# Moving the effective LoRA-B products from the end of the first attention block to the end of the second, with the loads, evictions, peaks and waits that go with them

A Trainium2 kernel in raw Bass, reviewed for correctness before it was run.

## The reference

~~~python
import numpy as np
import jax
import jax.numpy as jnp
def _softmax(x, axis=-1):
    return jax.nn.softmax(x, axis=axis)
def _gelu(x):
    return jax.nn.gelu(x, approximate=True)
def _silu(x):
    return jax.nn.silu(x)
def _sigmoid(x):
    return jax.nn.sigmoid(x)
def _layernorm(x, axis=-1, eps=1e-05):
    m = jnp.mean(x, axis=axis, keepdims=True)
    v = jnp.var(x, axis=axis, keepdims=True)
    return (x - m) / jnp.sqrt(v + eps)
def _scatter_add(tgt, idx, src, axis=0):
    return tgt.at[idx].add(src)
def _segment_sum(src, seg, n):
    return jax.ops.segment_sum(src, seg, n)
kernel_name = 'mk_xattn_ffn_d1_seqx_r2_a8d380'
def setup_inputs(seed: int=0):
    np.random.seed(seed)
    _w = jnp.asarray
    def _rec_inputs():
        import jax
        import jax.numpy as jnp
        _rk = jax.random.key(seed)
        x = -0.000125 + 0.9999 * jax.random.normal(jax.random.fold_in(_rk, 1), (2, 1024, 2048), jnp.float32)
        _lenS = 1024 - jax.random.randint(jax.random.fold_in(_rk, 7), (2,), 0, max(1, 1024 // 4) + 1, jnp.int32)
        _lenS2 = 2048 - jax.random.randint(jax.random.fold_in(_rk, 8), (2,), 0, max(1, 2048 // 4) + 1, jnp.int32)
        _ctx_4096P = jax.random.normal(jax.random.fold_in(_rk, 11), (2, 16, 2048), jnp.float32)
        _ctx_4096c = jax.random.dirichlet(jax.random.fold_in(_rk, 511), 0.3 * jnp.ones((16,), jnp.float32), (2, 2048))
        _ctx_4096t = jnp.einsum('bsk,bkd->bsd', _ctx_4096c, _ctx_4096P)
        _ctx_4096t = _ctx_4096t * jax.lax.rsqrt(jnp.mean(jnp.square(_ctx_4096t)) + 1e-12) * 0.953939
        ctx_4096 = -5.72187e-05 + 0.999849 * (_ctx_4096t + 0.3 * jax.random.normal(jax.random.fold_in(_rk, 611), (2, 2048, 2048), jnp.float32))
        return (x, ctx_4096)
    x, ctx_4096 = _rec_inputs()
    def _L0_xattn_setup():
        import jax, jax.numpy as jnp
        import numpy as np
        QMIN = 0.0
        QMAX = 255.0
        def fake_quant(x, scale, zp):
            s = scale.reshape(())
            z = zp.reshape(())
            q = jnp.clip(jnp.round(x / s + z), QMIN, QMAX)
            return (q - z) * s
        key = jax.random.key(seed)
        k1, k2 = jax.random.split(key)
        B, M, K, N = (4, 1024, 2048, 2048)
        x1 = jax.random.normal(k1, (B, M, K), dtype=jnp.float32)
        x2 = jax.random.normal(k2, (B, K, N), dtype=jnp.float32)
        x1_scale = jnp.full((1,), 8.0 / 255.0, dtype=jnp.float32)
        x1_zp = jnp.full((1,), 128.0, dtype=jnp.float32)
        x2_scale = jnp.full((1,), 8.0 / 255.0, dtype=jnp.float32)
        x2_zp = jnp.full((1,), 128.0, dtype=jnp.float32)
        return {'x1': x1, 'x2': x2, 'x1_scale': x1_scale, 'x1_zp': x1_zp, 'x2_scale': x2_scale, 'x2_zp': x2_zp}
    _L0_xattn_all = _L0_xattn_setup()
    _L0_xattn_in = {k: v for k, v in _L0_xattn_all.items() if k in ('x1_scale', 'x1_zp', 'x2_scale', 'x2_zp')}
    del _L0_xattn_all
    def _L0_ffn_setup():
        import jax, jax.numpy as jnp
        import numpy as np
        B, T, D_IN, D_OUT = (8, 1024, 2048, 2048)
        N_LORAS, RANK = (16, 32)
        SCALING = 1.0
        key = jax.random.key(seed)
        ks = jax.random.split(key, 8)
        std = 1.0 / D_IN ** 0.5
        x = jax.random.normal(ks[0], (B, T, D_IN), dtype=jnp.float32)
        idx = jax.random.randint(ks[1], (B,), 0, N_LORAS)
        gate = jax.nn.one_hot(idx, N_LORAS, dtype=jnp.float32)
        kernel = jax.random.normal(ks[2], (D_IN, D_OUT), dtype=jnp.float32) * std
        bias = jnp.zeros((D_OUT,), dtype=jnp.float32)
        lora_A = jax.random.normal(ks[3], (N_LORAS, RANK, D_IN), dtype=jnp.float32) * std
        lora_B = jax.random.normal(ks[4], (N_LORAS, D_OUT, RANK), dtype=jnp.float32) * 0.01
        lora_A_shared = jax.random.normal(ks[5], (RANK, D_IN), dtype=jnp.float32) * std
        lora_B_shared = jax.random.normal(ks[6], (D_OUT, RANK), dtype=jnp.float32) * 0.01
        return {'x': x, 'gate': gate, 'kernel': kernel, 'bias': bias, 'lora_A': lora_A, 'lora_B': lora_B, 'lora_A_shared': lora_A_shared, 'lora_B_shared': lora_B_shared}
    _L0_ffn_all = _L0_ffn_setup()
    _L0_ffn_in = {k: v for k, v in _L0_ffn_all.items() if k in ('gate', 'kernel', 'bias', 'lora_A', 'lora_B', 'lora_A_shared', 'lora_B_shared')}
    del _L0_ffn_all
    return {'x': x, 'ctx_4096': ctx_4096, 'L0_xattn_x1_scale': _L0_xattn_in['x1_scale'], 'L0_xattn_x1_zp': _L0_xattn_in['x1_zp'], 'L0_xattn_x2_scale': _L0_xattn_in['x2_scale'], 'L0_xattn_x2_zp': _L0_xattn_in['x2_zp'], 'L0_ffn_gate': _L0_ffn_in['gate'], 'L0_ffn_kernel': _L0_ffn_in['kernel'], 'L0_ffn_bias': _L0_ffn_in['bias'], 'L0_ffn_lora_A': _L0_ffn_in['lora_A'], 'L0_ffn_lora_B': _L0_ffn_in['lora_B'], 'L0_ffn_lora_A_shared': _L0_ffn_in['lora_A_shared'], 'L0_ffn_lora_B_shared': _L0_ffn_in['lora_B_shared']}
def reference(x, ctx_4096, L0_xattn_x1_scale, L0_xattn_x1_zp, L0_xattn_x2_scale, L0_xattn_x2_zp, L0_ffn_gate, L0_ffn_kernel, L0_ffn_bias, L0_ffn_lora_A, L0_ffn_lora_B, L0_ffn_lora_A_shared, L0_ffn_lora_B_shared):
    import jax
    import jax.numpy as jnp
    def _L0_xattn_ref(x1, x2, x1_scale, x1_zp, x2_scale, x2_zp):
        import jax, jax.numpy as jnp
        import numpy as np
        QMIN = 0.0
        QMAX = 255.0
        def fake_quant(x, scale, zp):
            s = scale.reshape(())
            z = zp.reshape(())
            q = jnp.clip(jnp.round(x / s + z), QMIN, QMAX)
            return (q - z) * s
        q1 = fake_quant(x1, x1_scale, x1_zp)
        q2 = fake_quant(x2, x2_scale, x2_zp)
        return jnp.matmul(q1, q2)
    def _L0_ffn_ref(x, gate, kernel, bias, lora_A, lora_B, lora_A_shared, lora_B_shared):
        import jax, jax.numpy as jnp
        import numpy as np
        B, T, D_IN, D_OUT = (8, 1024, 2048, 2048)
        N_LORAS, RANK = (16, 32)
        SCALING = 1.0
        base_out = jnp.matmul(x, kernel) + bias
        b = gate.shape[0]
        x_flat = x.reshape(b, -1, x.shape[-1])
        A_eff = jnp.einsum('bn,nri->bri', gate, lora_A)
        B_eff = jnp.einsum('bn,nor->bor', gate, lora_B)
        Ax = jnp.einsum('bri,bti->btr', A_eff, x_flat)
        delta_flat = jnp.einsum('bor,btr->bto', B_eff, Ax)
        Ax_s = jnp.einsum('ri,bti->btr', lora_A_shared, x_flat)
        delta_flat = delta_flat + jnp.einsum('or,btr->bto', lora_B_shared, Ax_s)
        delta = delta_flat.reshape(x.shape[:-1] + (kernel.shape[-1],))
        return base_out + (SCALING * delta).astype(base_out.dtype)
    x = x + _L0_xattn_ref(_layernorm(x, axis=-1), ctx_4096, L0_xattn_x1_scale, L0_xattn_x1_zp, L0_xattn_x2_scale, L0_xattn_x2_zp)
    x = x + _L0_ffn_ref(_layernorm(x, axis=-1), L0_ffn_gate, L0_ffn_kernel, L0_ffn_bias, L0_ffn_lora_A, L0_ffn_lora_B, L0_ffn_lora_A_shared, L0_ffn_lora_B_shared)
    return x
_drawn_inputs = setup_inputs
def setup_inputs(seed=0):
    import zlib
    import numpy as np
    out = dict(_drawn_inputs(seed))
    spreads = {'L0_ffn_bias': (0.0, 2.0)}
    factors = {'L0_ffn_gate': 8.0,
     'L0_ffn_lora_A': 8.0,
     'L0_ffn_lora_B': 8.0,
     'L0_ffn_lora_A_shared': 29.247,
     'L0_ffn_lora_B_shared': 29.643,
     'L0_ffn_kernel': 8.0}
    for name, (base, spread) in spreads.items():
        noise = np.random.default_rng([zlib.crc32(name.encode()), seed]).standard_normal(out[name].shape)
        drawn = base * np.exp(spread * noise) if base else spread * noise
        out[name] = jnp.asarray(drawn.astype(out[name].dtype))
    for name, factor in factors.items():
        out[name] = (out[name] * factor).astype(out[name].dtype)
    return out
~~~

## The kernel before

This version passed the check below.

Parts that the change does not touch are left out, as marked.

~~~python
from contextlib import ExitStack
import concourse.bass as bass
from concourse import mybir
F32 = mybir.dt.float32
F16 = mybir.dt.float16
BF16 = mybir.dt.bfloat16
I32 = mybir.dt.int32
I16 = mybir.dt.int16
ALU = mybir.AluOpType
ACT = mybir.ActivationFunctionType
AX = mybir.AxisListType
RED = bass.bass_isa.ReduceOp
P = 128
ROUND = 1.5 * 2.0 ** 23
CENTRE = 127.0
ONES = 2.0 ** 5
COL_SCALE = 2.0 ** -16
EPS = 1e-5
Y_SCALE = 2.0 ** 9
A_TOP = 2.0 ** 3
P_SCALE = 2.0 ** -9
W_TOP = 2.0 ** 13
TINY = 2.0 ** -40
EXPONENT = 0x7F800000
def build(nc, x, ctx_in, par, w, bias, lora_a, lora_b, lora_as, lora_bs, out):
    NBATCH, TOK, D = x.shape
    KT = D // P
    TILES = TOK // P
    NW = 512
    NBLK = D // NW
    NG = 4
    GU = KT // NG
    NGATE = par.shape[1] - 4
    RANK = lora_bs.shape[0]
    NQ = lora_a.shape[2]
    GPB = NGATE // NBATCH
    GT = TOK // GPB
    TPG = GT // P
    RQ = RANK // NQ
    GQ = RQ * NGATE
    R2 = 2 * RANK
    ag_scratch = nc.dram_tensor("ag_scratch", (RANK, NGATE, D), F32, kind="Internal").ap()
    a_scratch = nc.dram_tensor("a_scratch", (NGATE, 2 * R2, D), F16, kind="Internal").ap()
    ag_rows = ag_scratch.rearrange("(q h r) g i -> (h r g) q i", h=2, q=NQ // 2)
    q_scratch = nc.dram_tensor("q_scratch", (TILES, P, D), BF16, kind="Internal").ap()
    bg_scratch = nc.dram_tensor("bg_scratch", (RANK, NGATE, D), F32, kind="Internal").ap()
# ... lines 47 to 52 left out
    with ExitStack() as es:
        def sb(name, shape, dt):
            return es.enter_context(nc.sbuf_tensor(name, shape, dt))
        def sem(name):
            return es.enter_context(nc.semaphore(name))
# ... lines 58 to 70 left out
        psum = es.enter_context(nc.psum_tensor("psum", [P, 8, NW], F32))
# ... lines 72 to 85 left out
        KC = KT // NBLK
# ... lines 87 to 92 left out
        PT = TILES // 2
# ... lines 94 to 120 left out
        def col(i):
            return sc[:, i:i + 1]
        (SP0, SP1, SP2, SP3, IS1, IS2, S12, D1F, D2S, KD, T0, T1, MX_A, MX_W, MX_B, PW_A, PW_W, PW_B,
         SA, ISA, SS, RSTD, ROUND_BACK, VEPS, ROOT, D1, ONE) = [col(i) for i in range(27)]
        RC = sc[:, 30:38]
        RSUM0 = 38
        RSUM = sc[:, RSUM0:RSUM0 + TILES]
        MV = sc[:, 46:48]
        WMX = sc[:, 48:48 + NG]
# ... lines 130 to 132 left out
        BMX = sc[:, 60:60 + NBLK + 1]
# ... lines 134 to 136 left out
        AMX = sc[:, 112:112 + 4]
        NEG_HALF = sc[:, 104:106]
# ... lines 139 to 142 left out
        SUMS = TILES - 3
# ... lines 144 to 148 left out
        psum_full = sem("psum_full")
        evicted = sem("evicted")
        x_in = [sem(f"x_in{n}") for n in range(TILES)]
        res_in = [sem(f"res_in{n}") for n in range(NBLK)]
# ... lines 153 to 189 left out
        pa_full = sem("pa_full")
        pa_act = sem("pa_act")
        pa_dve = sem("pa_dve")
        a_peaks = sem("a_peaks")
        ag_dram = [sem(f"ag_dram{n}") for n in range(NBLK)]
# ... lines 195 to 203 left out
        peaks = sem("peaks")
        be_full = sem("be_full")
        bg_dram = [sem(f"bg_dram{n}") for n in range(NBLK)]
        scales = sem("scales")
# ... lines 208 to 224 left out
        MAXED = 2
# ... lines 226 to 264 left out
        CB = TILES - 1
        ax_bank = [TILES - 1, TILES - 2, 0, 1]
        LNB = 3
        LNL = LNB * (NBLK - 2)
        saved_by = [LNB - LNB // 2, LNB // 2]
        SAVED = [(NBLK - 2) * n + (TILES - LNL) // 2 for n in saved_by]
# ... lines 271 to 274 left out
        BLOCK_IN = MAXED // 2 + NG // 2 + 4
        block = es.enter_context(nc.Block())
        @block.sync
        def _(sp):
# ... lines 279 to 290 left out
            def turn_y(b, t):
                turn_high(b, t)
                turn_low(b, t)
            def load_ctx(b, j, gs):
                for g in gs:
                    i = grp1(b, j, g)
                    if j or g >= 2:
                        sp.wait_ge(act_conv, act1(b, j, g) - 1)
                    if b == 0 and j == 1 and g < 2:
                        sp.wait_ge(act_conv, g + 1)
                    elif b:
                        sp.wait_ge(converted, i - 1)
                    sp.dma_start(stage[:, i % 2, :, :], ctx_v[b, j, g]).then_inc(stage_in[i % 2], 16)
            def load_lora_b(c):
                sp.wait_ge(pa_full, 2 * c + 2)
                sp.dma_start(lb_slot(c), lora_b[c]).then_inc(lb_in[c], 16)
            def load_gates(b):
                if b == 0:
                    for n in range(NBLK):
                        sp.wait_ge(ag_dram[n], 16)
                    sp.wait_ge(be_full, 6)
                else:
                    sp.wait_ge(base_done, NBLK * TILES)
                for g in range(GPB):
                    sp.dma_start(a_rows[g * RANK:(g + 1) * RANK, :], ag_scratch[:, b * GPB + g, :]).then_inc(ag_in, 16)
            def load_first_w(g):
                if g < 2:
                    sp.wait_ge(be_full, 2 + 2 * g)
                else:
                    sp.wait_ge(w_peaks, g - 1)
                sp.dma_start(w_first(g), w_v[0, g].rearrange("p u n -> p (u n)")).then_inc(w_in[g % 2], 16)
            sp.wait_ge(x_in[1], 16)
            load_ctx(0, 0, [0, 1])
            for t in range(PT, TILES):
                turn_q(t)
            load_ctx(0, 1, [0, 1])
            sp.wait_ge(q_rows, SUMS)
            sp.dma_start(ash, lora_as.rearrange("r (a i) -> (r a) i", a=P // RANK)).then_inc(sh_in, 16)
            sp.dma_start(bsh, lora_bs.rearrange("r (a o) -> (r a) o", a=P // RANK)).then_inc(bsh_in, 16)
            load_lora_b(0)
            load_lora_b(1)
            load_ctx(0, 1, [2])
            load_lora_b(2)
            load_lora_b(3)
            load_ctx(0, 1, [3])
            sp.wait_ge(be_full, 8)
            load_ctx(0, 2, [0, 1])
            load_gates(0)
            load_ctx(0, 2, [2, 3])
            load_first_w(0)
            load_first_w(1)
            load_ctx(0, 3, [0, 1])
            load_first_w(2)
            load_ctx(0, 3, [2])
            load_first_w(3)
            load_ctx(0, 3, [3])
            def turn_next(b, t):
                if t < 2:
                    sp.wait_ge(turned[t % 2], turns1(b, t) - 16)
                else:
                    sp.wait_ge(turned[t % 2], turns1(b, t - 2))
                sp.wait_ge(base_done, TILES * blk2(b, 0) - TILES + t + 1)
                sp.dma_start_transpose(lhs_q[:, :, t * P:(t + 1) * P], q_scratch[t]).then_inc(turned[t % 2], 16)
            def ctx_block(b, j):
                for g in range(NG):
                    sp.wait_ge(act_conv, j * NG + (act1(b, 0, g) - 1))
                    h = grp1(b, 0, g) % 2
                    sp.dma_start(stage[:, h, :, :], ctx_v[b][bass.ds(j, 1), g].rearrange("a p u n -> p (a u) n")).then_inc(
                        stage_in[h], 16)
            def load_w(b, j, g, index):
                src = w_v[j, g] if isinstance(j, int) else w_v[bass.ds(j, 1), g].rearrange("a p u n -> p (a u) n")
# ... lines 362 to 396 left out
            for b in range(NBATCH):
                if b:
                    load_ctx(b, 0, [0, 1])
                    for t in range(5):
                        turn_next(b, t)
                    load_ctx(b, 0, [2])
                    turn_next(b, 5)
                    load_ctx(b, 0, [3])
                    turn_next(b, 6)
                    turn_next(b, 7)
                    load_ctx(b, 1, [0, 1])
                    load_gates(b)
                    load_ctx(b, 1, [2, 3])
                    with sp.Fori(2, NBLK) as j:
                        ctx_block(b, j)
                w_block(b, 0)
                sp.wait_ge(a_dram, a_saved(b))
# ... lines 414 to 441 left out
        def _(pool):
# ... lines 443 to 478 left out
            def store_a_part(c):
                pool.wait_ge(pa_act, c + 1)
                pool.wait_ge(pa_dve, c + 1)
                pool.dma_start(ag_rows[:, :, c * NW:(c + 1) * NW],
                               a_part[c].rearrange("p (q i) -> p q i", q=NQ // 2)).then_inc(ag_dram[c], 16)
            def load_next_x(b, t):
                pool.wait_ge(q_rows, t + SUMS * b)
                pool.sem_inc(go, 1)
                pool.dma_start(xn[:, :], x_tile[b][bass.ds(t, 1), :, :].rearrange("a p d -> p (a d)")).then_inc(x_in[0], 16)
            def largest(n, src, dst):
                pool.wait_ge(red_in, n)
                pool.partition_all_reduce(dst, src, P, RED.max).then_inc(red_out, 1)
# ... lines 491 to 511 left out
                if reg:
                    pool.wait_ge(biased, bb * TILES)
                    pool.sem_inc(go, 1)
                else:
                    if b:
                        pool.wait_ge(with_col, NBLK * TILES)
                    pool.wait_ge(psum_full, (blk(b, 0, NBLK - 1) + 1) * TILES)
                pool.dma_start(bias_sb[:, :], bias_row[:, bass.ds(j * NW, NW)].to_broadcast([P, NW])).then_inc(bias_in, 16)
                pool.wait_ge(bias_in, (bb + 1) * 16)
                for t in range(TILES):
                    if not reg:
                        pool.wait_ge(with_row, b * TILES + t + 1)
                    v = x2[:, t, bass.ds(j * NW, NW)]
                    pool.tensor_tensor(v, v, bias_sb[:, :], ALU.add).then_inc(biased, 1)
            def store(b, j, bk, tiles=range(TILES)):
                for t in tiles:
                    pool.wait_ge(evicted, bk * TILES + t + 1)
                    pool.sem_inc(go, 1)
                    pool.dma_start(out_v[b][:, t, bass.ds(j, 1), :].rearrange("p a n -> p (a n)"),
                                   x2[:, t, bass.ds(j * NW, NW)]).then_inc(stored, 16)
            bias_row = bias.rearrange("(a n) -> a n", a=1)
            for b in range(NBATCH):
                if b == 0:
                    for c in range(NBLK):
                        store_a_part(c)
                    for c in range(NBLK):
                        pool.wait_ge(be_act, c + 1)
                        pool.wait_ge(be_dve, c + 1)
                        pool.dma_start(bg_rows[:, :, c * NW:(c + 1) * NW],
                                       b_part[c].rearrange("p (q o) -> p q o", q=NQ // 2)).then_inc(bg_dram[c], 16)
                    largest(1, MX_A, PW_A)
                    largest(2, MX_B, PW_B)
                    store_shared()
                    store_a(b)
                    largest(3, MX_W, PW_W)
                else:
                    add_column(b, 0)
                    load_residual(b, NBLK - 1)
                    add_column(b, 1)
                    store_a(b)
                    add_column(b, 2)
                    add_column(b, 3)
                add_bias(b, 0, blk2(b, 0), False)
                if b == 0:
                    largest(4, MX_W, PW_W)
                store(b, 0, blk(b, 1, 0))
                if b + 1 < NBATCH:
                    pool.wait_ge(y_lo, TILES * (b + 1))
                with pool.Fori(1, NBLK - 1) as j:
                    if b + 1 < NBATCH:
                        load_next_x(b + 1, LNB * (j - 1))
                    add_bias(b, j, j + blk2(b, 0), True)
                    if b + 1 < NBATCH:
                        for i in range(1, LNB):
                            load_next_x(b + 1, LNB * (j - 1) + i)
                    if b == 0:
# ... lines 568 to 580 left out
                for t in range(TILES):
                    pool.wait_ge(evicted, blk(b, 1, NBLK - 1) * TILES + t + 1)
                    pool.dma_start(out_v[b][:, t, NBLK - 1, :], x2[:, t, (NBLK - 1) * NW:D]).then_inc(stored, 16)
            pool.wait_ge(stored, 16 * NBATCH * NBLK * TILES)
        @block.scalar
        def _(act):
# ... lines 587 to 625 left out
            def conv_ctx(b, j, g, n_in):
# ... lines 627 to 630 left out
                if b == 0 and j == 1 and g >= 2:
                    act.wait_ge(head_act, g - 1)
                elif b == 0 and j == 1:
                    act.wait_ge(q_turned[6 + g], 16)
                    act.wait_ge(dve_rows, 2 + g)
# ... lines 636 to 669 left out
            def ctx_freed(b, j, g):
# ... lines 671 to 674 left out
                return base_done, TILES * blk2(b, 0)
            def ctx_block(b, j, gs=range(NG)):
                for g in gs:
                    conv_ctx(b, j, g, in_ctx(b, j, g))
# ... lines 679 to 695 left out
            def a_eff_out(c):
                act.wait_ge(pa_full, 2 * c + 1)
                if c < 2:
                    act.wait_ge(q_rows, SUMS)
                    act.wait_ge(dve_rows, 1)
                    act.wait_ge(q_turned[4 + c], 16)
                act.activation(a_part[c][:, 0:NW], psum[:, 2 * c, :], ACT.Copy).then_inc(pa_act, 1)
            def shared_hi():
                act.wait_ge(a_scale, 1)
# ... lines 705 to 707 left out
            def rows_hi(b):
                act.wait_ge(be_full, 8)
                act.wait_ge(ag_in, 16 * GPB * (b + 1))
                act.activation(a_f16[:, 0, :], a_rows, ACT.Copy, scale=SA).then_inc(a_hi, 1)
            def b_eff_out(c):
                act.wait_ge(be_full, 2 * c + 1)
                act.wait_ge(ag_dram[c], 16)
                act.wait_ge(a_peaks, c + 1)
# ... lines 716 to 720 left out
            turn_out(0, range(2))
            ctx_block(0, 0, [0])
            turn_out(1, range(2))
            ctx_block(0, 0, [1])
            relu_rows(2)
            relu_rows(3)
# ... lines 727 to 731 left out
                relu_rows(t)
            for b in range(NBATCH):
                def column(j):
                    n = b * NBLK + j
                    act.wait_ge(csum_full, n + 1)
                    if b and j < 2:
                        act.wait_ge(biased, b * NBLK * TILES)
                    if b == 0:
                        act.activation(col_parts[:, j % 2, :], psum[:, CB, :], ACT.Copy, scale=D1).then_inc(col_hi, 1)
                    else:
                        if j:
                            act.wait_ge(with_col, j * TILES)
                        act.activation(bias_sb[:, :], psum[:, CB, :], ACT.Copy, scale=D1F).then_inc(col_row, 1)
                def row_term(t):
                    act.wait_ge(rows_ready, b + 1)
                    act.activation(x2[:, t, :], x2[:, t, :], ACT.Identity, bias=RC[:, t:t + 1]).then_inc(with_row, 1)
                if b == 0:
                    act.wait_ge(gmat_in, 1)
                    column(0)
                    for t in range(SUMS):
                        sum_rows(t)
                    for c in range(NBLK):
                        a_eff_out(c)
                        if c < 2:
                            ctx_block(b, 1, [c])
                    ctx_block(b, 1, [2])
                    for c in range(NBLK):
                        if c == NBLK - 1:
                            ctx_block(b, 1, [3])
                        b_eff_out(c)
                    column(1)
                else:
                    ctx_block(b, 1, [0])
                    column(0)
                    ctx_block(b, 1, [1, 2, 3])
                for j in range(1, NBLK):
                    if j < NBLK - 1:
                        ctx_block(b, j + 1, [0])
                    if b or j > 1:
                        column(j)
                    if j < NBLK - 1:
                        ctx_block(b, j + 1, [1])
                    if j == 1:
                        if b == 0:
                            shared_hi()
                        rows_hi(b)
                    if j < NBLK - 1:
                        ctx_block(b, j + 1, [2, 3])
                def norm2_rows(t):
                    split_hi(b, t)
                    if t + 1 < TILES:
                        root(b, 1, t + 1)
                    row_term(t)
                root(b, 1, 0)
                split_hi(b, 0)
                root(b, 1, 1)
                w_groups(b, 0, [0, 1])
                split_hi(b, 1)
                root(b, 1, 2)
                w_groups(b, 0, [2, 3])
                split_hi(b, 2)
                root(b, 1, 3)
                row_term(0)
                row_term(1)
                row_term(2)
                norm2_rows(3)
                product_p(b, 0)
                b_groups(b, 0)
                for t in (4, 5, 6):
                    norm2_rows(t)
                product_p(b, 1)
                norm2_rows(7)
                product_p(b, 2)
                product_p(b, 3)
# ... lines 806 to 815 left out
                if b + 1 < NBATCH:
                    for t in range(LNL, TILES):
                        quantise_next(b + 1, t, t % 2, turns1(b + 1, t % 2) - 32)
                    ctx_block(b + 1, 0)
        @block.tensor
        def _(pe):
            def bank_free(k, t):
                if not (isinstance(k, int) and k == 0):
                    pe.wait_ge(evicted, (k - 1) * TILES + t + 1)
            def group1(j, t, g, by_pe=False):
                for u in range(GU):
                    k = g * GU + u
                    last = pe.matmul(psum[:, t, :], lhs_q[:, k, t * P:(t + 1) * P], ring_q[:, g, j % 2, u, :],
                                     start=(k == 0), stop=(k == KT - 1 and not by_pe))
                if g == NG - 1 and not by_pe:
                    last.then_inc(psum_full, 1)
                elif g < NG - 1 and t == TILES - 1:
                    last.then_inc(ring_free, 1)
            def ring_ready(b, j, g):
                if b == 0 and j == 0 and g >= 2:
                    pe.wait_ge(head_conv, g - 1)
                else:
                    pe.wait_ge(converted, grp1(b, j, g) + 1)
            def column_sum(b, j):
                n = b * NBLK + j
                if n:
                    pe.wait_ge(summed, n)
                    bank_free(blk(b, 0, j), CB)
                    if n == 1:
                        pe.wait_ge(be_dve, NBLK)
                    pe.matmul(psum[:, CB, :], ones[:, :], qfold[:, n % 2, :], start=True, stop=True).then_inc(csum_full, 1)
                else:
                    pe.wait_ge(pats, 5)
                    for g in range(NG):
                        for u in range(GU):
                            last = pe.matmul(psum[:, CB, :], ones_b[:, :], ring_q[:, g, 0, u, :],
                                             start=(g == 0 and u == 0), stop=(g == NG - 1 and u == GU - 1))
                    last.then_inc(csum_full, 1)
            def column_term(j, tiles):
                pe.wait_ge(col_ready, j + 1)
                for t in tiles:
                    pe.matmul(psum[:, t, :], ones[:, :], col_parts[:, j % 2, :], start=False, stop=True).then_inc(psum_full, 1)
            def tile_start(b, j, t):
                if j == 0:
                    if b:
                        pe.wait_ge(turned[t % 2], turns1(b, t))
                    else:
                        if t < PT:
                            pe.wait_ge(turn_low, t + 1)
                            pe.wait_ge(turn_high, t + 1)
                        else:
                            pe.wait_ge(q_turned[t], 16)
                bank_free(blk(b, 0, j), t)
                if t == CB and b:
                    pe.wait_ge(col_row, j + 1)
                if b == 0 and j == 1:
                    pe.wait_ge(be_dve if t % 2 else be_act, t // 2 + 1)
            def a_effective(n):
                c = n // 2
                pe.wait_ge(gmat_in, 1)
                if n % 2 == 0:
                    pe.wait_ge(la_in[c], 16)
                pe.wait_ge(evicted, n + 1)
                for h in range(2):
                    last = pe.matmul(psum[:, n, :], g_pad[:, (1 - h) * GQ:(3 - h) * GQ], la_slot(c)[:, 2 * (n % 2) + h, :],
                                     start=(h == 0), stop=(h == 1))
                last.then_inc(pa_full, 1)
            def b_effective(n):
                c = n // 2
                if n % 2 == 0:
                    pe.wait_ge(lb_in[c], 16)
                pe.wait_ge(pa_dve if n % 2 else pa_act, c + 1)
                for h in range(2):
                    last = pe.matmul(psum[:, n, :], g_pad[:, (1 - h) * GQ:(3 - h) * GQ], lb_slot(c)[:, 2 * (n % 2) + h, :],
                                     start=(h == 0), stop=(h == 1))
                last.then_inc(be_full, 1)
            def turn(t):
                if t == 0:
                    pe.wait_ge(ident_ready, 1)
                pe.wait_ge(rounded, t + 1)
                for h in range(2):
                    if t:
                        pe.wait_ge(turn_high if h else turn_low, t)
                    for k in range(KT // 2):
                        kk = h * KT // 2 + k
                        last = pe.matmul(turn_bank(h)[:, k, :], q_slots[t][:, kk * P:(kk + 1) * P], ident_b,
                                         start=True, stop=True)
                    last.then_inc(turn_full, 1)
            def first_block():
                turn(0)
                turn(1)
                for g in range(2):
                    ring_ready(0, 0, g)
                    for t in range(2):
                        if g == 0:
                            tile_start(0, 0, t)
                        group1(0, t, g, True)
                turn(2)
                turn(3)
                for t in range(2, PT):
                    tile_start(0, 0, t)
                    for g in range(2):
                        group1(0, t, g, True)
                for g in range(2, NG):
                    ring_ready(0, 0, g)
                    for t in range(PT):
                        group1(0, t, g, True)
                column_sum(0, 0)
                pe.wait_ge(pats, 6)
                for t in range(PT, TILES):
                    tile_start(0, 0, t)
                    for g in range(NG):
                        group1(0, t, g, True)
                    column_term(0, range(t + 1) if t == PT else [t])
                for n in range(8):
                    a_effective(n)
                for n in range(8):
                    b_effective(n)
            def first_by_tile(b, j):
                tail = 2 if j == NBLK - 1 else 0
                for t in range(TILES - tail):
                    tile_start(b, j, t)
                    for g in range(NG):
                        if t == 0:
                            ring_ready(b, j, g)
                        group1(j, t, g, b == 0)
                    if t == (0 if j else 2):
                        column_sum(b, j)
                    first = 1 if tail else TILES // 2 - 1
                    if b == 0 and t >= first:
                        column_term(j, range(t + 1) if t == first else [t])
                if tail:
                    for t in range(TILES - tail, TILES):
                        tile_start(b, j, t)
                    for g in range(NG):
                        for t in range(TILES - tail, TILES):
                            group1(j, t, g, b == 0)
                    if b == 0:
                        column_term(j, range(TILES - tail, TILES))
            def base(b, t, j, k, gi):
                bank_free(k, t)
                for g in range(NG):
                    if t == 0:
# ... lines 959 to 976 left out
            def base_group(t, g):
# ... lines 978 to 983 left out
                    last = pe.matmul(psum[:, t, :], lo, ring[:, g, 0, u, :], start=False, stop=False)
                if g == NG - 1:
                    last.then_inc(base_done, 1)
                elif t == TILES - 1:
                    last.then_inc(ring_free, 1)
            def delta(t):
                g, c = t // TPG, t % TPG * P
                pe.matmul(psum[:, t, :], p_st[:, g, 0, c:c + P], b_st[:, g, :], start=False, stop=False)
                pe.matmul(psum[:, t, :], p_st[:, g, 1, c:c + P], b_st[:, g, :], start=False,
                          stop=True).then_inc(psum_full, 1)
            def lora_in(b, g):
                bank = ax_bank[g]
                pe.wait_ge(a_in, 16 * (b * GPB + g + 1))
                k = blk(b, 1, 0)
                pe.wait_ge(evicted, (k - 1) * TILES + bank + 1 if g < 2 else k * TILES + bank + 1)
                for kk in range(KT):
                    for h in range(2):
                        last = pe.matmul(psum[:, bank, 0:GT], a_st[:, kk, :], lhs[:, h, kk, g * GT:(g + 1) * GT],
                                         start=(kk == 0 and h == 0), stop=(kk == KT - 1 and h == 1))
                last.then_inc(ax_done, 1)
            for b in range(NBATCH):
                if b == 0:
                    first_block()
                for j in range(0 if b else 1, NBLK):
                    first_by_tile(b, j)
                k = blk(b, 1, 0)
                def high_in(t):
                    pe.wait_ge(turned[0], turns2(b, t, 0))
                def low_in(t):
                    pe.wait_ge(turned[1], turns2(b, t, 1))
                def tile_in(t):
                    high_in(t)
                    low_in(t)
                def base0_pair():
                    tile_in(0)
                    bank_free(k, 0)
                    pe.wait_ge(converted, grp_w(b, 0, 0) + 1)
                    base_group(0, 0)
                    high_in(1)
                    bank_free(k, 1)
                    high_group(1, 0)
                    pe.wait_ge(converted, grp_w(b, 0, 1) + 1)
                    base_group(0, 1)
                    low_in(1)
                    low_group(1, 0)
                    base_group(1, 1)
                    for g in range(2, NG):
                        pe.wait_ge(converted, grp_w(b, 0, g) + 1)
                        for t in range(2):
                            base_group(t, g)
                def base0(t):
# ... lines 1035 to 1073 left out
        def _(dve):
# ... lines 1075 to 1202 left out
            def evict1(b, j, t):
# ... lines 1204 to 1207 left out
                dve.scalar_tensor_tensor(out=v, in0=psum[:, t, :], scalar=S12, in1=v,
                                         op0=ALU.mult, op1=ALU.add).then_inc(evicted, 1)
            def early_stats2(b, t):
                dve.wait_ge(evicted, blk(b, 0, NBLK - 2) * TILES + t + 1)
                for c in range(NBLK - 1):
                    dve.bn_stats(stats[:, t % 2, c, :], x2[:, t, c * NW:(c + 1) * NW])
            def late_stats2(b, t, first=NBLK - 1):
                dve.wait_ge(evicted, blk(b, 0, NBLK - 1) * TILES + t + 1)
                for c in range(first, NBLK):
                    last = dve.bn_stats(stats[:, t % 2, c, :], x2[:, t, c * NW:(c + 1) * NW])
# ... lines 1218 to 1234 left out
            def evict2(b, j, t):
# ... lines 1236 to 1239 left out
                dve.scalar_tensor_tensor(out=v, in0=psum[:, t, :], scalar=of_block(INVS0, j), in1=v,
                                         op0=ALU.mult, op1=ALU.add).then_inc(evicted, 1)
            def product_p(b, g):
                n = b * GPB + g
# ... lines 1244 to 1249 left out
                last.then_inc(p_sum, 1)
                dve.wait_ge(p_sum, n + 1)
                dve.wait_ge(p_hi, n + 1)
                dve.scalar_tensor_tensor(out=p_st[:, g, 1, :], in0=psum[:, bank, GT:2 * GT],
                                         scalar=P_SCALE, in1=p_st[:, g, 0, :],
                                         op0=ALU.mult, op1=ALU.subtract).then_inc(p_ready, 1)
            def power_of_two(dst, src):
                then(dve.tensor_scalar(T0, src, TINY, None, ALU.max))
                then(dve.tensor_scalar(dst.bitcast(I32), T0.bitcast(I32), EXPONENT, None, ALU.bitwise_and))
            def evict_and_convert(b, j):
                if b == 0 and j == 0:
                    for t in range(TILES):
                        evict1(b, j, t)
                    copy_a(0)
                    ctx_group(b, j + 1, 0)
                    copy_a(1)
                    ctx_group(b, j + 1, 1)
                    copy_a(2)
                    copy_a(3)
                    row_terms(b)
                    peak_a(0)
                    peak_a(1)
                    peak_a(2)
                    ctx_group(b, j + 1, 2)
                    peak_a(3)
                    for c in range(NBLK - 1):
                        copy_b(c)
                    ctx_group(b, j + 1, 3)
                    copy_b(NBLK - 1)
                    return
                if j == 0:
                    row_terms(b)
                ctx_group(b, j + 1, 0)
                if b == 0:
                    column_low(j)
                ctx_group(b, j + 1, 1)
                if b == 0 and j == 1:
                    power_a()
                if b == 0 and j == 2:
                    max_of_first_w(1)
                for t in range(4):
                    evict1(b, j, t)
                if j == 1:
                    if b == 0:
                        shared_low()
                    rows_low(b)
                ctx_group(b, j + 1, 2)
                for t in range(4, 6):
                    evict1(b, j, t)
                ctx_group(b, j + 1, 3)
                for t in range(6, TILES):
                    evict1(b, j, t)
            def peak_a(c):
                dve.wait_ge(pa_act, c + 1)
                dve.wait_ge(pa_dve, c + 1)
                dve.tensor_reduce(AMX[:, c:c + 1], a_part[c], AX.X, ALU.max, apply_absolute_value=True).then_inc(a_peaks, 1)
            def peaks_a():
                dve.wait_ge(sh_in, 16)
                then(dve.tensor_reduce(MX_A, ash, AX.X, ALU.max, apply_absolute_value=True))
                dve.wait_ge(a_peaks, NBLK)
                then(dve.tensor_reduce(T0, AMX, AX.X, ALU.max))
                dve.tensor_tensor(MX_A, MX_A, T0, ALU.max).then_inc(red_in, 1)
            def copy_a(c):
                dve.wait_ge(pa_full, 2 * c + 2)
                if c < 2:
                    dve.wait_ge(q_rows, SUMS)
                    dve.wait_ge(q_turned[4 + c], 16)
                dve.tensor_copy(a_part[c][:, NW:2 * NW], psum[:, 2 * c + 1, :]).then_inc(pa_dve, 1)
            def copy_b(c):
                dve.wait_ge(be_full, 2 * c + 2)
                dve.wait_ge(ag_dram[c], 16)
                dve.tensor_copy(b_part[c][:, NW:2 * NW], psum[:, 2 * c + 1, :]).then_inc(be_dve, 1)
# ... lines 1322 to 1333 left out
            def power_a():
                dve.wait_ge(red_out, 1)
                power_of_two(PW_A, PW_A)
                then(dve.reciprocal(SA, PW_A))
                then(dve.tensor_scalar(SA, SA, A_TOP, None, ALU.mult))
                dve.reciprocal(ISA, SA).then_inc(a_scale, 1)
# ... lines 1340 to 1376 left out
            SCALE_STEPS = 7
# ... lines 1378 to 1413 left out
            turn_out(2)
            stats1(5, range(2, NBLK))
            variance([4, 5])
            head_group(2)
            turn_out(3)
            scale_rows([4, 5], 3)
            head_group(3)
            stats1(6, range(2))
            round1(4)
            stats1(6, range(2, NBLK))
            round1(5)
            stats1(7)
            variance([6, 7])
            scale_rows([6, 7], 4)
            round1(6)
            round1(7)
            column_low(0)
            for t in range(SUMS, TILES):
                sum_rows(t)
            LAP = 6 * LNB + SCALE_STEPS
            for b in range(NBATCH):
                for j in range(NBLK - 1):
                    evict_and_convert(b, j)
                    if b == 0 and j == 0:
                        peaks_a()
                        peaks_b()
                    if b == 0 and j == 1:
                        max_of_first_w(0)
                    if b == 0 and j == 2:
                        max_of_first_w(2)
                j = NBLK - 1
                if b == 0:
                    column_low(j)
                    max_of_first_w(3)
                    all_of_w(0)
                    power_b()
                early_stats2(b, 0)
                evict1(b, j, 0)
                late_stats2(b, 0)
                if b == 0:
                    product_scale(0)
                early_stats2(b, 1)
                norm2(b, 0)
                evict1(b, j, 1)
                late_stats2(b, 1)
                low2(b, 0)
                evict1(b, j, 2)
                norm2(b, 1)
                evict1(b, j, 3)
                w_group(b, 0, 0)
                low2(b, 1)
                w_group(b, 0, 1)
# ... lines 1466 to 1542 left out
_INS = (("x", "x"), ("ctx_in", "ctx_4096"),
# ... lines 1544 to 1546 left out
def kernel(**inputs):
# ... lines 1548 to 1558 left out
    for short, name in _INS:
        if short == "par":
            small = [_np.asarray(inputs[n]).reshape(1) for n in name]
            a = _np.concatenate([_np.tile(_np.concatenate(small), (128, 1)),
# ... lines 1563 to 1567 left out
        args[short] = nc.dram_tensor(f"in_{short}", a.shape, _mybir.dt.from_np(a.dtype), kind="ExternalInput").ap()
    shape = tuple(arrays["in_x"].shape)
    args["out"] = nc.dram_tensor("out", shape, _mybir.dt.float32, kind="ExternalOutput").ap()
# ... lines 1571 to 1573 left out
~~~

## The change

The change takes the gate-weighted LoRA-B matmuls (`b_effective`) out of the crowded tail of context block 0 and runs them after block 1, so that block 1's matmuls start sooner. ACT and DVE evict the B products after converting block 2's context, and the shared and gate-row scaling for batch 0 moves one block later. SP loads all of block 1's context before the LoRA-B slabs and no longer waits for all eight B products before it starts on block 2. Pool reduces A's peak ahead of the B stores, because DVE needs that scale in block 1.

~~~diff
--- before.py
+++ after.py
@@ -326,15 +326,11 @@
             load_ctx(0, 1, [0, 1])
             sp.wait_ge(q_rows, SUMS)
             sp.dma_start(ash, lora_as.rearrange("r (a i) -> (r a) i", a=P // RANK)).then_inc(sh_in, 16)
             sp.dma_start(bsh, lora_bs.rearrange("r (a o) -> (r a) o", a=P // RANK)).then_inc(bsh_in, 16)
-            load_lora_b(0)
-            load_lora_b(1)
-            load_ctx(0, 1, [2])
-            load_lora_b(2)
-            load_lora_b(3)
-            load_ctx(0, 1, [3])
-            sp.wait_ge(be_full, 8)
+            load_ctx(0, 1, [2, 3])
+            for c in range(NBLK):
+                load_lora_b(c)
             load_ctx(0, 2, [0, 1])
             load_gates(0)
             load_ctx(0, 2, [2, 3])
             load_first_w(0)
@@ -533,14 +529,14 @@
             for b in range(NBATCH):
                 if b == 0:
                     for c in range(NBLK):
                         store_a_part(c)
+                    largest(1, MX_A, PW_A)
                     for c in range(NBLK):
                         pool.wait_ge(be_act, c + 1)
                         pool.wait_ge(be_dve, c + 1)
                         pool.dma_start(bg_rows[:, :, c * NW:(c + 1) * NW],
                                        b_part[c].rearrange("p (q o) -> p q o", q=NQ // 2)).then_inc(bg_dram[c], 16)
-                    largest(1, MX_A, PW_A)
                     largest(2, MX_B, PW_B)
                     store_shared()
                     store_a(b)
                     largest(3, MX_W, PW_W)
@@ -753,13 +749,9 @@
                     for c in range(NBLK):
                         a_eff_out(c)
                         if c < 2:
                             ctx_block(b, 1, [c])
-                    ctx_block(b, 1, [2])
-                    for c in range(NBLK):
-                        if c == NBLK - 1:
-                            ctx_block(b, 1, [3])
-                        b_eff_out(c)
+                    ctx_block(b, 1, [2, 3])
                     column(1)
                 else:
                     ctx_block(b, 1, [0])
                     column(0)
@@ -770,14 +762,17 @@
                     if b or j > 1:
                         column(j)
                     if j < NBLK - 1:
                         ctx_block(b, j + 1, [1])
-                    if j == 1:
+                    if j == 2 - b:
                         if b == 0:
                             shared_hi()
                         rows_hi(b)
                     if j < NBLK - 1:
                         ctx_block(b, j + 1, [2, 3])
+                    if b == 0 and j == 1:
+                        for c in range(NBLK):
+                            b_eff_out(c)
                 def norm2_rows(t):
                     split_hi(b, t)
                     if t + 1 < TILES:
                         root(b, 1, t + 1)
@@ -841,8 +836,10 @@
                 if n:
                     pe.wait_ge(summed, n)
                     bank_free(blk(b, 0, j), CB)
                     if n == 1:
+                        pe.wait_ge(pa_dve, NBLK)
+                    elif n == 2:
                         pe.wait_ge(be_dve, NBLK)
                     pe.matmul(psum[:, CB, :], ones[:, :], qfold[:, n % 2, :], start=True, stop=True).then_inc(csum_full, 1)
                 else:
                     pe.wait_ge(pats, 5)
@@ -868,8 +865,10 @@
                 bank_free(blk(b, 0, j), t)
                 if t == CB and b:
                     pe.wait_ge(col_row, j + 1)
                 if b == 0 and j == 1:
+                    pe.wait_ge(pa_dve if t % 2 else pa_act, t // 2 + 1)
+                if b == 0 and j == 2:
                     pe.wait_ge(be_dve if t % 2 else be_act, t // 2 + 1)
             def a_effective(n):
                 c = n // 2
                 pe.wait_ge(gmat_in, 1)
@@ -883,9 +882,9 @@
             def b_effective(n):
                 c = n // 2
                 if n % 2 == 0:
                     pe.wait_ge(lb_in[c], 16)
-                pe.wait_ge(pa_dve if n % 2 else pa_act, c + 1)
+                pe.wait_ge(evicted, TILES + n + 1)
                 for h in range(2):
                     last = pe.matmul(psum[:, n, :], g_pad[:, (1 - h) * GQ:(3 - h) * GQ], lb_slot(c)[:, 2 * (n % 2) + h, :],
                                      start=(h == 0), stop=(h == 1))
                 last.then_inc(be_full, 1)
@@ -928,10 +927,8 @@
                         group1(0, t, g, True)
                     column_term(0, range(t + 1) if t == PT else [t])
                 for n in range(8):
                     a_effective(n)
-                for n in range(8):
-                    b_effective(n)
             def first_by_tile(b, j):
                 tail = 2 if j == NBLK - 1 else 0
                 for t in range(TILES - tail):
                     tile_start(b, j, t)
@@ -1005,8 +1002,11 @@
                 if b == 0:
                     first_block()
                 for j in range(0 if b else 1, NBLK):
                     first_by_tile(b, j)
+                    if b == 0 and j == 1:
+                        for n in range(8):
+                            b_effective(n)
                 k = blk(b, 1, 0)
                 def high_in(t):
                     pe.wait_ge(turned[0], turns2(b, t, 0))
                 def low_in(t):
@@ -1271,12 +1271,9 @@
                     peak_a(1)
                     peak_a(2)
                     ctx_group(b, j + 1, 2)
                     peak_a(3)
-                    for c in range(NBLK - 1):
-                        copy_b(c)
                     ctx_group(b, j + 1, 3)
-                    copy_b(NBLK - 1)
                     return
                 if j == 0:
                     row_terms(b)
                 ctx_group(b, j + 1, 0)
@@ -1288,9 +1285,9 @@
                 if b == 0 and j == 2:
                     max_of_first_w(1)
                 for t in range(4):
                     evict1(b, j, t)
-                if j == 1:
+                if j == 2 - b:
                     if b == 0:
                         shared_low()
                     rows_low(b)
                 ctx_group(b, j + 1, 2)
@@ -1435,10 +1432,12 @@
                 for j in range(NBLK - 1):
                     evict_and_convert(b, j)
                     if b == 0 and j == 0:
                         peaks_a()
+                    if b == 0 and j == 1:
+                        for c in range(NBLK):
+                            copy_b(c)
                         peaks_b()
-                    if b == 0 and j == 1:
                         max_of_first_w(0)
                     if b == 0 and j == 2:
                         max_of_first_w(2)
                 j = NBLK - 1
~~~

## The check

The check is the build for the chip, then a run in the instruction-level simulator with its race detector on. The run must end, and the outputs must be finite and agree with the reference within bounds. The ways it can end:

A. it passes
B. a data race: two accesses to the same memory (SBUF, PSUM or DRAM) that nothing orders, a PSUM bank conflict among them
C. a semaphore race: a wait that different increments can meet, or an increment or clear that is not ordered with a wait and can change what the wait sees
D. deadlock or hang: instructions wait on each other for ever, whether the build finds the cycle, the simulator stops, or the run times out
E. NaN or inf turns up in an output or on the way
F. wrong values: finite, but they differ from the reference by more than the check allows
G. a read of memory that was never written or still holds another tile's data, or an access out of bounds
H. the build refuses the kernel: no space, an operand or instruction that the hardware rules do not allow, or a check of the builder such as low-precision accumulation
I. the chip stops the program with an error

## The review, before the run

Constants: TILES = 8, NBLK = 4, NG = 4. `evicted` is 8 after block 0, and tile t of block 1 raises it to 9 + t.

**Queue order, batch 0 (highest risk).** The new wait in `b_effective` is `pe.wait_ge(evicted, TILES + n + 1)`, so product n needs `evict1(0, 1, n)`. `be_full` rises by one per product.

- SP: after the LoRA-B slabs its list now has `load_ctx(0, 2, [0, 1])`, `load_gates(0)`, `load_ctx(0, 2, [2, 3])`. `load_gates(0)` is unchanged and holds `sp.wait_ge(be_full, 6)`. Products 0 to 5 must finish before SP fetches groups 2 and 3 of block 2.
- PE: product 4 waits for `evicted` >= 13 and product 5 for >= 14. Those are `evict1(0, 1, 4)` and `evict1(0, 1, 5)`.
- DVE: `evict_and_convert(0, 1)` runs groups 0 and 1 of block 2, then `for t in range(4): evict1(b, j, t)`, then `ctx_group(b, j + 1, 2)`, and only then `for t in range(4, 6)`. `evicted` stands at 12 when DVE reaches group 2.
- ACT: it runs `ctx_block(0, 2, [0])`, `[1]`, then `[2, 3]`. Group 2 needs its stage load, which SP has not issued.

The body of DVE's `ctx_group` is not shown. It has to consume group (0, 2, 2), which nobody has loaded, whether it reads the stage or ACT's result.

The cycle is closed. SP waits for `be_full` 6, which stops at 4. PE waits for `evicted` 13, which stops at 12. DVE waits for conversion of group (0, 2, 2). ACT waits for that stage load, which sits behind SP's wait. Pool waits in its B-store loop for `be_act`/`be_dve`, which come still later on ACT and DVE. Nothing outside this ring raises any of these semaphores.

The old version had no such cycle. Its B products waited only on `pa_act`/`pa_dve` and `lb_in`, and all came before block 1's matmuls. The old `be_full` 8 and 6 waits therefore depended on no block 2 load.

**Does anything break earlier?**

- PSUM banks 0–7, A products: even banks are read by ACT (`pa_act`) and odd by DVE (`pa_dve`). Block 1's `tile_start` now waits `pa_dve if t % 2 else pa_act` at `t // 2 + 1`, which is right for each bank.
- Bank CB = 7: `column_sum(0, 1)` waits for `pa_dve` >= 4, so the last odd bank has been read. Block 1's tile 7 follows the `col_ready` wait in `column_term` at t = 3.
- B products into bank n: ordered after that tile's eviction. Block 2 waits on `be_dve`/`be_act`, and `column_sum` with n == 2 waits for `be_dve` >= 4.
- LoRA slots: `load_lora_b(c)` still waits for `pa_full` >= 2c + 2. `load_ctx(0, 1, [2, 3])` depends on earlier ACT groups, and those need A products but no B product, so this part advances.
- Stage halves: the dropped `be_full` 8 wait did not protect them. The old order already loaded stage group (0, 1, 3) while B slabs were live.
- `power_a` needs `red_out` >= 1. Moving `largest(1, ...)` before the B stores closes that possible cycle, because `peaks_a` still runs after block 0.
- `a_part`/`b_part` reuse: `b_eff_out` and `copy_b` keep the `ag_dram` wait, ACT keeps `a_peaks`, and DVE waits for `a_peaks` >= 4 in `peaks_a`, ahead of `copy_b`.
- `rows_hi`/`rows_low` use `j == 2 - b`, so batch 1 keeps j = 1 and batch 0 uses j = 2 on both engines.
- Formulas, dtypes and shapes are unchanged, so numerics offer no new fault.

The place that deserves the least trust is `load_gates(0)` between the two halves of block 2's context load. Loading groups 2 and 3 before it would remove this edge: DVE could then reach evictions 4 to 7 and let the B products finish.

Chances: A 3%, B 2%, C 1%, D 92%, E 0.3%, F 0.7%, G 0.5%, H 0.3%, I 0.2%.

Forecast: D.

## The result

The version deadlocked.

~~~text
DeadlockException: Deadlock detected!
simulate(): machine quiescent with 22 timeline(s) still parked — deadlock:
  core 0 I-1239: parked on SemWait { wait: SyncWait { sync_type: semaphore, id: 100, ant_name: Some("stage_in0"), wait_mode: sem_ge_imm, wait_value: Some(80), wait_reg: None }, receive_overhead_ns: 4 }
  core 0 I-2280: parked on DeviceAcquire { device: Engine { engine: PE, component: WAIT_STAGE }, role: OTHER, parts: DeviceParts { mask: 65535, mode: 0 } }
  core 0 I-2280: parked on SemWait { wait: SyncWait { sync_type: semaphore, id: 107, ant_name: Some("evicted"), wait_mode: sem_ge_imm, wait_value: Some(13), wait_reg: None }, receive_overhead_ns: 29 }
  core 0 I-2281: parked on DeviceAcquire { device: Engine { engine: PE, component: WAIT_STAGE }, role: OTHER, parts: DeviceParts { mask: 65535, mode: 0 } }
  core 0 I-2283: parked on DeviceAcquire { device: Engine { engine: PE, component: WAIT_STAGE }, role: OTHER, parts: DeviceParts { mask: 65535, mode: 0 } }
  core 0 I-2284: parked on DeviceAcquire { device: Engine { engine: PE, component: WAIT_STAGE }, role: OTHER, parts: DeviceParts { mask: 65535, mode: 0 } }
  core 0 I-2286: parked on DeviceAcquire { device: Engine { engine: PE, component: WAIT_STAGE }, role: OTHER, parts: DeviceParts { mask: 65535, mode: 0 } }
  core 0 I-5552: parked on SemWait { wait: SyncWait { sync_type: semaphore, id: 102, ant_name: Some("act_conv"), wait_mode: sem_ge_imm, wait_value: Some(9), wait_reg: None }, receive_overhead_ns: 7 }
  core 0 I-5554: parked on DeviceAcquire { device: Engine { engine: DVE, component: WAIT_STAGE }, role: OTHER, parts: DeviceParts { mask: 65535, mode: 0 } }
  core 0 I-576: parked on SemWait { wait: SyncWait { sync_type: semaphore, id: 129, ant_name: Some("be_act"), wait_mode: sem_ge_imm, wait_value: Some(1), wait_reg: None }, receive_overhead_ns: 8 }
  core 0 I-94: parked on SemWait { wait: SyncWait { sync_type: semaphore, id: 191, ant_name: Some("be_full"), wait_mode: sem_ge_imm, wait_value: Some(6), wait_reg: None }, receive_overhead_ns: 0 }
  Core 0: DVE waits for ACT, ACT waits for SP, SP waits for PE, PE waits for DVE.
  The program has branches, so an instruction said to be still to come may never run.
  Core 0: DVE is stuck at I-5552 (TensorScalarPtr, kernel.py:1167): act_conv (Sem102) is 8 and must be >= 9. ACT I-1240 (Activation, kernel.py:632) would add 1, but comes 1 instruction after I-1239, where ACT is stuck; 57 more instructions would add to it.
[cut]
~~~

## The repair

A later version passed the same check. Against the failing version:

~~~diff
--- before.py
+++ after.py
@@ -324,21 +324,20 @@
             for t in range(PT, TILES):
                 turn_q(t)
             load_ctx(0, 1, [0, 1])
             sp.wait_ge(q_rows, SUMS)
             sp.dma_start(ash, lora_as.rearrange("r (a i) -> (r a) i", a=P // RANK)).then_inc(sh_in, 16)
             sp.dma_start(bsh, lora_bs.rearrange("r (a o) -> (r a) o", a=P // RANK)).then_inc(bsh_in, 16)
             load_ctx(0, 1, [2, 3])
             for c in range(NBLK):
                 load_lora_b(c)
-            load_ctx(0, 2, [0, 1])
+            load_ctx(0, 2, range(NG))
             load_gates(0)
-            load_ctx(0, 2, [2, 3])
             load_first_w(0)
             load_first_w(1)
             load_ctx(0, 3, [0, 1])
             load_first_w(2)
             load_ctx(0, 3, [2])
             load_first_w(3)
             load_ctx(0, 3, [3])
             def turn_next(b, t):
                 if t < 2:
~~~

## Why

The fault is one SP wait that the change left in place while moving what satisfies it. `load_gates(0)` holds `sp.wait_ge(be_full, 6)`. SP's order puts it between `load_ctx(0, 2, [0, 1])` and `load_ctx(0, 2, [2, 3])`.

Before the change, the eight B products ran at the end of `first_block()` and waited on `lb_in` and on `pa_dve`/`pa_act`. `be_full` could reach 6 without any load of block 2. After the change they run behind `first_by_tile(0, 1)`, and each waits with `pe.wait_ge(evicted, TILES + n + 1)`.

The four engines, each in its own code order:

- PE runs products 0 to 3, then product 4, then product 5. Product 4 needs `evicted` at 8 + 4 + 1 = 13. That is the parked wait, `wait_value: Some(13)`. `be_full` therefore stands at 4, two products short of 6.
- DVE, in `evict_and_convert(0, 1)`, runs `evict1` for tiles 0 to 3, then `ctx_group(b, j + 1, 2)`, then tiles 4 and 5. The eviction PE needs is behind the group. `evicted` is 8 + 4 = 12.
- ACT converts groups in order. Groups 0 and 1 of block 0, four of block 1 and two of block 2 make 8. The tool says "act_conv (Sem102) is 8 and must be >= 9", so DVE lacks the ninth, group (0, 2, 2). ACT's increment comes one instruction after I-1239, where ACT is stuck.
- ACT waits at I-1239 for `stage_in0` to reach 80, which is five loads of 16. SP's printed order up to the gates issues the even groups (0,0,0), (0,1,0), (0,1,2) and (0,2,0), which gives 64. The fifth is (0,2,2), and it is behind `load_gates(0)`.
- SP waits for `be_full` at 6 (I-94). The increment comes from product 5, which is behind product 4 on PE.

The tool closes the same ring: "DVE waits for ACT, ACT waits for SP, SP waits for PE, PE waits for DVE." Pool's wait for `be_act` at 1 is a consequence. ACT reaches `b_eff_out` only after `ctx_block(b, j + 1, [2, 3])`, and nothing in the ring waits for Pool.

The repair replaces `load_ctx(0, 2, [0, 1])` by `load_ctx(0, 2, range(NG))` and deletes the later `load_ctx(0, 2, [2, 3])`. These are one move, and it is the whole repair. In batch 0 block 2 the loads of groups 2 and 3 hold no wait of their own but the one on `act_conv`, that is for earlier ACT conversions, and no wait on a B product stands before them in SP's order. ACT can convert group 2, DVE passes its group and evicts tiles 4 and 5, PE runs products 4 and 5, and `be_full` reaches 6.

This is a cure. The edge from SP to PE no longer stands before a load the ring needs, and the `be_full` wait itself is kept. The repair did not restore the deleted `be_full` 8 wait, so its removal was not the cause.

The bodies behind kernel.py:1167 and kernel.py:632 are left out. That group (0, 2, 2) is the blocked one rests on the counts above. The final values of `evicted` and `be_full` are derived, since the printed part of the message gives only the thresholds. Why `load_gates(0)` needs 6 products is not shown.

## On a chip

A chip would hang too: the cycle lies in the in-order instruction streams and their semaphore waits, not in a checker rule. The Trainium skill's "Debugging Trainium Hangs" names an unsatisfiable set of semaphore waits as a usual cause of a kernel hang, and the run would be expected to end in a timeout. No chip run is shown.

## The review in hindsight

The forecast was right in letter and in mechanism. The deciding step was to place the moved wait against the unmoved one: "SP waits for `be_full` 6, which stops at 4. PE waits for `evicted` 13, which stops at 12." The thresholds 6 and 13 are the ones the tool printed; the stopping values 4 and 12 are derived.

The review left open whether DVE's `ctx_group` reads the stage or ACT's result, and showed that the ring closes either way. The message settles what DVE waits for, though not what it reads: DVE was parked on `act_conv`.

It also named the move that the repair made, loading groups 2 and 3 before `load_gates(0)`, and found that the dropped `be_full` 8 wait did not protect the stage halves. The repaired version, which passed without that wait, bears this out. No real flaw stands out.

## What to carry to other kernels

When a change moves the producer of a semaphore to a later point, look up every wait on that semaphore, including waits in lines the change does not touch. For each one, list what its engine has queued behind the wait, and ask whether the producer's new prerequisites need any of it. Follow the chain through each engine's in-order list with real counts until it ends at something that waits on nothing still to come or returns to a wait already on the chain. In a load queue, issue what other engines need to reach the producer before the wait on that producer, and check first that this wait does not also guard the memory those loads write.
